# A change to a kernel

A Trainium2 kernel in Tile for eight cores. Each change is traced through the code before it is run; then its result is given, and at the end why.

## The inputs

From the reference program:

~~~python
kernel_name = 'mk_adj_resnorm_d2_adj_r2_90cfc2'
~~~

The reference program's inputs, by name, type and shape, before any split over the cores:

~~~text
x: bfloat16 [4096, 128]
adj: bfloat16 [4096, 4096]
L0_gnn_x2: bfloat16 [4096, 128]
L0_gnn_eps1: bfloat16 [1]
L0_gnn_eps2: bfloat16 [1]
L0_gnn_W1: bfloat16 [3, 128, 128]
L0_gnn_b1: bfloat16 [3, 128]
L0_gnn_W2: bfloat16 [3, 128, 128]
L0_gnn_b2: bfloat16 [3, 128]
L0_gnn_Wm: bfloat16 [128, 256]
L0_gnn_bm: bfloat16 [128]
L1_gnn_gcn_w: bfloat16 [128, 128]
L1_gnn_gcn_b: bfloat16 [128]
L1_gnn_ln_g: bfloat16 [128]
L1_gnn_ln_b: bfloat16 [128]
L1_gnn_w_in: bfloat16 [128, 512]
L1_gnn_conv_w: bfloat16 [256, 4]
L1_gnn_conv_b: bfloat16 [256]
L1_gnn_w_xp: bfloat16 [256, 40]
L1_gnn_w_dt: bfloat16 [8, 256]
L1_gnn_b_dt: bfloat16 [256]
L1_gnn_A_log: bfloat16 [256, 16]
L1_gnn_D_skip: bfloat16 [256]
L1_gnn_w_out: bfloat16 [256, 128]
~~~

## The kernel

This version passes the check below. Lines that stand in the diff are not repeated here, as marked.

~~~python
from contextlib import ExitStack
import concourse.bass as bass
from concourse import mybir
from concourse.masks import make_identity
BF = mybir.dt.bfloat16
F32 = mybir.dt.float32
AF = mybir.ActivationFunctionType
ALU = mybir.AluOpType
GROUP = [list(range(8))]
N = 4096
KB = 32
NS = 2
W = 259
OD, EV = 2, 131
EPS = 1e-5
def input_shard_spec():
    return {}
def kernel(tc, ins, outs):
    nc = tc.nc
    out = outs[0]
# ... lines 21 to 32 stand in the diff
        def mm(o, l, r, st=True, sp=True):
            nc.tensor.matmul(o, l, r, start=st, stop=sp)
# ... lines 35 to 41 stand in the diff
                nc.sync.dma_start(
# ... lines 43 to 59 stand in the diff
        ident = cst.tile([128, 128], BF, name="ident")
        make_identity(nc, ident[:])
        gd = nc.gpsimd.dma_start
        w_nat = cst.tile([128, 8, 128], BF, name="w_nat")
# ... lines 64 to 111 stand in the diff
        nc.vector.memset(epsc[:], EPS)
# ... lines 113 to 120 stand in the diff
        cas = [cst.tile([128, 514], BF, name=f"cas{i}") for i in range(4)]
        for c in cas:
            nc.vector.memset(c[:, 0:1], 0.0)
            nc.vector.memset(c[:, 513:514], 0.0)
        xs_dt = [cst.tile([128, 8, 128], BF, name=f"xsdt{j}") for j in range(NS)]
        for t in xs_dt:
# ... lines 127 to 146 stand in the diff
        rsel = cst.tile([128, 2, 4, 128], BF, name="rsel")
        a_sc = cst.tile([128, 4], F32, name="a_sc")
        lng = cst.tile([128, 2], F32, name="lng")
        dsk = cst.tile([128, 2], F32, name="dsk")
        cw = cst.tile([128, 2, 4], F32, name="cw")
        diag = cst.tile([128, 4, 2, 128], BF, name="diag")
        w_k = cst.tile([128, 4, 2, 128], BF, name="w_k")
# ... lines 154 to 203 stand in the diff
            for i, src in enumerate(srcs):
                st = wk.tile([128, 6], F32, name="st")
                nc.vector.bn_stats(st[:], src)
                nc.vector.bn_aggr(mv[:, i, :], st[:])
            lv = wk.tile([128, n, 1], F32, name="lv")
            nc.scalar.activation(lv[:], mv[:, :, 1:2], AF.Ln, bias=epsc[:])
            nc.scalar.activation(lv[:], lv[:], AF.Exp, scale=-0.5)
            for i in range(n):
                nc.vector.tensor_scalar(dsts[i], srcs[i], mv[:, i, 0:1], lv[:, i, :], ALU.subtract, ALU.mult)
        def l1_products(i, j):
# ... lines 214 to 257 stand in the diff
            pre = wk.tile([128, 128], F32, name="pre")
            nc.vector.tensor_tensor(pre[:], pl[:], xb[:, j, two, :], ALU.add)
            layer_norm([pre[:]], [x_new[:, j, two, :]])
            dst = x_all[:, j * 8:(j + 1) * 8, two, :]
            with tc.collective(replica_groups=GROUP, shared_outs=[dst], sems=1) as cc:
# ... lines 263 to 278 stand in the diff
            nc.tensor.transpose(pt[:, kb, :], src, ident[0:6, 0:6])
        for j in range(NS):
# ... lines 281 to 319 stand in the diff
            nc.vector.tensor_scalar(h[:], hn[:], lng[:, 0:1], lng[:, 1:2], ALU.mult, ALU.add)
# ... lines 321 to 326 stand in the diff
                for e in range(2):
                    mm(px[:, a, e, :], brow[:, OFF_CB + a * 128:OFF_CB + (a + 1) * 128], ones[:, 0:128], True, False)
# ... lines 329 to 445 stand in the diff
                (sem,) = cc.sems
# ... lines 447 to 452 stand in the diff
            po = ps.tile([128, 2, 128], F32, name="po", tag="c", bufs=2)
# ... lines 454 to 475 stand in the diff
~~~

## The check

Each version is built for the chip and then run in the instruction-level simulator with its race detector on. The run must end, and the outputs must be finite and agree with the reference within bounds. A version can fail by a data race, a semaphore race, a deadlock, NaN or inf, wrong values, a read of memory that it has not written, or a refusal by the build. The simulator fills memory that was never written with NaN and refuses most reads of bytes that still belong to an earlier tile. Tile gives a tile its slot at its first write; tiles of one tag take their slots in the order in which the code first writes them, while other ready work may be reordered; a deadlock over slots is found when the kernel is built.

## Change 1, to the kernel above

~~~diff
--- before.py
+++ after.py
@@ -21,12 +21,14 @@
     pid_s = nc.sync.partition_id()
     pid_v = nc.vector.partition_id()
     pid_g = nc.gpsimd.partition_id()
+    ET = mybir.EngineType
     with (
         tc.tile_pool(name="cst", bufs=1) as cst,
         tc.tile_pool(name="big", bufs=1) as big,
         tc.tile_pool(name="wk", bufs=2) as wk,
         tc.tile_pool(name="ps", bufs=1, space=bass.MemoryType.PSUM) as ps,
         ExitStack() as late,
+        tc.manual_schedule(engines={ET.PE, ET.Activation, ET.DVE, ET.Pool, ET.SP}),
     ):
         early = ExitStack()
         st1 = early.enter_context(tc.tile_pool(name="st1", bufs=1))
@@ -35,7 +37,7 @@
         nc.scalar.preload_act_table_set("natural_log_exp_and_others")
         adj = ins["adj"]
         adj_v = adj[:, :].rearrange("(b p two) k -> b two p k", p=128, two=2)
-        adj_n = [st1.tile([128, N], BF, name="adjn", bufs=3) for _ in range(2 * NS)]
+        adj_n = [st1.tile([128, N], BF, name="adjn", bufs=4) for _ in range(2 * NS)]
         def load_adj(i, pieces):
             w = N // pieces
             for c in range(pieces):
@@ -43,17 +45,21 @@
                     out=adj_n[i][:, c * w:(c + 1) * w],
                     in_=adj_v[bass.ds(pid_s + (i // 2) * 8, 1), i % 2, :, c * w:(c + 1) * w].rearrange("u p k -> (u p) k"),
                 )
+        xr = cst.tile([128, NS, 2, 128], BF, name="xr")
+        x2r = st1.tile([128, NS, 2, 128], BF, name="x2r")
+        for t, name in ((xr, "x"), (x2r, "L0_gnn_x2")):
+            for j in range(NS):
+                nc.sync.dma_start(
+                    out=t[:, j],
+                    in_=ins[name][:, :].rearrange("(b p two) f -> b p two f", p=128, two=2)[bass.ds(pid_s + j * 8, 1)].rearrange("u p two f -> (u p) two f"),
+                )
         xk = st1.tile([128, 16, 2, 128], BF, name="xk")
         x2k = st1.tile([128, 16, 2, 128], BF, name="x2k")
         halo = st1.tile([6, N], BF, name="halo")
-        xr = cst.tile([128, NS, 2, 128], BF, name="xr")
-        x_v = ins["x"][:, :].rearrange("(b p two) f -> p b two f", p=128, two=2)
         load_adj(0, 4)
-        nc.sync.dma_start(out=xk[:], in_=x_v)
-        nc.sync.dma_start(out=x2k[:], in_=ins["L0_gnn_x2"][:, :].rearrange("(b p two) f -> p b two f", p=128, two=2))
-        load_adj(1, 1)
-        load_adj(2, 1)
-        load_adj(3, 1)
+        load_adj(1, 2)
+        load_adj(2, 2)
+        load_adj(3, 2)
         wrap = nc.sync.snap((pid_s * 256 + (N - 3)) % N)
         nc.sync.dma_start(out=halo[0:3, :], in_=adj[bass.ds(wrap, 3), :])
         nc.sync.dma_start(out=halo[3:6, :], in_=adj[bass.ds(pid_s * 256 + 2045, 3), :])
@@ -64,48 +70,52 @@
         for t, name in enumerate(("L0_gnn_W1", "L0_gnn_W2")):
             gd(out=w_nat[:, 3 * t:3 * t + 3, :], in_=ins[name][:, :, :].rearrange("l o f -> o l f"))
         gd(out=w_nat[:, 6:8, :], in_=ins["L0_gnn_Wm"][:, :].rearrange("o (t f) -> o t f", t=2))
-        OFF_B1, OFF_B2, OFF_BM, OFF_GB, OFF_CB, OFF_DT = 0, 384, 768, 896, 1024, 1280
-        brow = cst.tile([128, 1536], BF, name="brow")
+        for t, src in ((xk, xr), (x2k, x2r)):
+            dst = t[:].rearrange("p (j r) two f -> p j r (two f)", j=NS)
+            with tc.collective(replica_groups=GROUP, shared_outs=[dst], sems=1) as cc:
+                (sem,) = cc.sems
+                inc = cc.remote_dma_broadcast_einops(
+                    dst, src[:].rearrange("p j two f -> p j (two f)"), remote_sem=sem, repeat="R p j f -> S p j R f")
+                cc.wait_inc(sem, inc, acquire=[dst])
+        bcol_b = cst.tile([128, 9], BF, name="bcol_b")
+        for t, name in enumerate(("L0_gnn_eps1", "L0_gnn_eps2")):
+            gd(out=bcol_b[:, 6 + t:7 + t], in_=ins[name][:].rearrange("(u o) -> u o", u=1).to_broadcast([128, 1]))
+        for t, name in enumerate(("L0_gnn_b1", "L0_gnn_b2")):
+            gd(out=bcol_b[:, 3 * t:3 * t + 3], in_=ins[name][:, :].rearrange("l o -> o l"))
+        bm_b = cst.tile([128, 128], BF, name="bm_b")
+        gd(out=bm_b[:], in_=ins["L0_gnn_bm"][:].rearrange("(u o) -> u o", u=1).to_broadcast([128, 128]))
+        gd(out=bcol_b[:, 8:9], in_=ins["L1_gnn_gcn_b"][:].rearrange("(p o) -> p o", o=1))
+        OFF_CB, OFF_DT = 0, 256
+        brow = cst.tile([128, 512], BF, name="brow")
         nc.vector.memset(brow[:], 0.0)
-        for o, n, name in ((OFF_B1, 384, "L0_gnn_b1"), (OFF_B2, 384, "L0_gnn_b2")):
-            gd(out=brow[0:1, o:o + n], in_=ins[name][:, :].rearrange("(u l) o -> u (l o)", u=1))
-        eps_b = cst.tile([128, 2], BF, name="eps_b")
-        for t, name in enumerate(("L0_gnn_eps1", "L0_gnn_eps2")):
-            gd(out=eps_b[:, t:t + 1], in_=ins[name][:].rearrange("(u o) -> u o", u=1).to_broadcast([128, 1]))
-        for j in range(NS):
-            nc.sync.dma_start(
-                out=xr[:, j, :, :],
-                in_=ins["x"][:, :].rearrange("(b p two) f -> b p two f", p=128, two=2)[bass.ds(pid_s + j * 8, 1)].rearrange("u p two f -> (u p) two f"),
-            )
-        for o, n, name in ((OFF_BM, 128, "L0_gnn_bm"), (OFF_GB, 128, "L1_gnn_gcn_b"), (OFF_CB, 256, "L1_gnn_conv_b"), (OFF_DT, 256, "L1_gnn_b_dt")):
-            gd(out=brow[0:1, o:o + n], in_=ins[name][:].rearrange("(u o) -> u o", u=1))
-        gcn_w = cst.tile([128, 128], BF, name="gcn_w")
-        gd(out=gcn_w[:], in_=ins["L1_gnn_gcn_w"][:, :])
-        lng_b = cst.tile([128, 2], BF, name="lng_b")
-        for t, name in enumerate(("L1_gnn_ln_g", "L1_gnn_ln_b")):
-            gd(out=lng_b[:, t:t + 1], in_=ins[name][:].rearrange("(p o) -> p o", o=1))
+        w_xp = cst.tile([128, 2, 40], BF, name="w_xp")
+        gd(out=w_xp[:], in_=ins["L1_gnn_w_xp"][:, :].rearrange("(a p) k -> p a k", p=128))
         w_in = cst.tile([128, 512], BF, name="w_in")
         gd(out=w_in[:], in_=ins["L1_gnn_w_in"][:, :])
+        def late_weights():
+            gd(out=cw_b[:], in_=ins["L1_gnn_conv_w"][:, :].rearrange("(a p) k -> p a k", p=128))
+            gd(out=w_dt[:], in_=ins["L1_gnn_w_dt"][:, :])
+            alog_v = ins["L1_gnn_A_log"][:, :].rearrange("(a c h d) n -> c (d n) a h", a=2, c=8, h=2)
+            for a in range(2):
+                gd(out=alog_b[:, 2 * a:2 * a + 2], in_=alog_v[bass.ds(pid_g, 1), :, a, :].rearrange("u p h -> (u p) h"))
+            for o, name in ((OFF_CB, "L1_gnn_conv_b"), (OFF_DT, "L1_gnn_b_dt")):
+                gd(out=brow[0:1, o:o + 256], in_=ins[name][:].rearrange("(u o) -> u o", u=1))
+            gd(out=gcn_w[:], in_=ins["L1_gnn_gcn_w"][:, :])
+            for t, name in enumerate(("L1_gnn_ln_g", "L1_gnn_ln_b")):
+                gd(out=lng_b[:, t:t + 1], in_=ins[name][:].rearrange("(p o) -> p o", o=1))
+            gd(out=dsk_b[:], in_=ins["L1_gnn_D_skip"][:].rearrange("(a p) -> p a", p=128))
+            gd(out=w_out[:], in_=ins["L1_gnn_w_out"][:, :].rearrange("(a p) o -> p a o", p=128))
         cw_b = cst.tile([128, 2, 4], BF, name="cw_b")
-        gd(out=cw_b[:], in_=ins["L1_gnn_conv_w"][:, :].rearrange("(a p) k -> p a k", p=128))
-        w_xp = cst.tile([128, 2, 40], BF, name="w_xp")
-        gd(out=w_xp[:], in_=ins["L1_gnn_w_xp"][:, :].rearrange("(a p) k -> p a k", p=128))
         w_dt = cst.tile([8, 256], BF, name="w_dt")
-        gd(out=w_dt[:], in_=ins["L1_gnn_w_dt"][:, :])
+        alog_b = cst.tile([128, 4], BF, name="alog_b")
+        gcn_w = cst.tile([128, 128], BF, name="gcn_w")
+        lng_b = cst.tile([128, 2], BF, name="lng_b")
         dsk_b = cst.tile([128, 2], BF, name="dsk_b")
-        gd(out=dsk_b[:], in_=ins["L1_gnn_D_skip"][:].rearrange("(a p) -> p a", p=128))
         w_out = cst.tile([128, 2, 128], BF, name="w_out")
-        gd(out=w_out[:], in_=ins["L1_gnn_w_out"][:, :].rearrange("(a p) o -> p a o", p=128))
-        alog_b = cst.tile([128, 4], BF, name="alog_b")
-        alog_v = ins["L1_gnn_A_log"][:, :].rearrange("(a c h d) n -> c (d n) a h", a=2, c=8, h=2)
-        for a in range(2):
-            gd(out=alog_b[:, 2 * a:2 * a + 2], in_=alog_v[bass.ds(pid_g, 1), :, a, :].rearrange("u p h -> (u p) h"))
-        ones = cst.tile([128, W], BF, name="ones")
+        ones = cst.tile([128, 256], BF, name="ones")
         nc.vector.memset(ones[:], 1.0)
         mean_m = cst.tile([128, 128], BF, name="mean_m")
         nc.vector.memset(mean_m[:], 1.0 / 128)
-        cen_m = cst.tile([128, 128], BF, name="cen_m")
-        nc.vector.tensor_tensor(cen_m[:], ident[:], mean_m[:], ALU.subtract)
         eighth = cst.tile([128, 128], BF, name="eighth")
         nc.vector.memset(eighth[:], 0.125)
         epsc = cst.tile([128, 1], F32, name="epsc")
@@ -113,8 +123,6 @@
         hmask = cst.tile([128, 8], F32, name="hmask")
         nc.vector.memset(hmask[:], 1.0)
         nc.vector.memset(hmask[:, 0:1], 0.0)
-        hm = cst.tile([128, 1], F32, name="hm")
-        nc.vector.tensor_copy(hm[:], hmask[:, bass.ds(pid_v, 1)])
         states = [cst.tile([128, 2 + NS * 1024], BF, name=f"state{q}") for q in range(4)]
         for q in range(4):
             nc.vector.memset(states[q][:, 0:2], 0.0)
@@ -127,20 +135,23 @@
             nc.vector.memset(t[64:128].rearrange("p r m -> p (r m)"), 0.0)
         xs_du = [cst.tile([32, 8, 256], BF, name=f"xsdu{j}") for j in range(NS)]
         bcs = [cst.tile([128, 4, 8, 128], BF, name=f"bcs{j}") for j in range(NS)]
+        hm = cst.tile([128, 1], F32, name="hm")
+        cen_m = cst.tile([128, 128], BF, name="cen_m")
         w_t = cst.tile([128, 8, 128], BF, name="w_t")
-        twoeps = cst.tile([128, 2], F32, name="twoeps")
-        xb = cst.tile([128, NS, 2, 128], F32, name="xb")
+        bcol = cst.tile([128, 9], F32, name="bcol")
+        xb = cst.tile([128, NS, 2, 128], BF, name="xb")
         def setup_l0():
-            nc.vector.tensor_scalar(twoeps[:], eps_b[:], 2.0, None, ALU.add)
+            nc.vector.tensor_copy(hm[:], hmask[:, bass.ds(pid_v, 1)])
+            nc.vector.tensor_tensor(cen_m[:], ident[:], mean_m[:], ALU.subtract)
             pt = ps.tile([128, 8, 128], BF, name="pt", tag="c", bufs=2)
             for i in range(8):
                 nc.tensor.transpose(pt[:, i, :], w_nat[:, i, :], ident[:])
             nc.scalar.copy(w_t[:], pt[:])
+        def setup_cols():
+            nc.vector.tensor_copy(bcol[:], bcol_b[:])
+            nc.vector.tensor_scalar(bcol[:, 6:8], bcol[:, 6:8], 2.0, None, ALU.add)
         def setup_res():
-            bm_ps = ps.tile([128, 128], F32, name="bm_ps", tag="c", bufs=2)
-            mm(bm_ps[:], ones[:, 0:128], brow[:, OFF_BM:OFF_BM + 128])
-            for j in range(NS):
-                nc.vector.tensor_tensor(xb[:, j], xr[:, j], bm_ps[:].unsqueeze(1).to_broadcast([128, 2, 128]), ALU.add)
+            nc.vector.tensor_tensor(xb[:], xr[:], bm_b[:].unsqueeze(1).unsqueeze(1).to_broadcast([128, NS, 2, 128]), ALU.add)
         e0 = cst.tile([128, 4, 128], BF, name="e0")
         e1 = cst.tile([128, 4, 128], BF, name="e1")
         es = cst.tile([128, 4, 128], BF, name="es")
@@ -154,50 +165,55 @@
         xdt_t = cst.tile([8, 2, 128], BF, name="xdt_t")
         w_c = cst.tile([128, 2, 256], BF, name="w_c")
         w_bc = cst.tile([128, 2, 2, 128], BF, name="w_bc")
-        def setup_l1():
-            nc.vector.tensor_copy(lng[:], lng_b[:])
-            nc.vector.tensor_copy(dsk[:], dsk_b[:])
-            nc.vector.tensor_copy(cw[:], cw_b[:])
-            for k in range(4):
-                for a in range(2):
-                    nc.vector.tensor_scalar(diag[:, k, a, :], ident[:], cw[:, a, k:k + 1], None, ALU.mult)
-            for k in range(4):
-                pk = ps.tile([128, 2, 128], F32, name="pk", tag="c", bufs=2)
-                for a in range(2):
-                    mm(pk[:, a, :], ones[:, 0:128], diag[:, k, a, :])
-                nc.vector.tensor_tensor(w_k[:, k, :, :], pk[:], w_in[:, 0:256].rearrange("p (a c) -> p a c", a=2), ALU.mult)
-            pt = ps.tile([8, 2, 128], BF, name="pt8", tag="c", bufs=2)
-            for a in range(2):
-                nc.tensor.transpose(pt[:, a, :], w_xp[:, a, 0:8], ident[:])
-            nc.vector.tensor_copy(xdt_t[:], pt[:])
-            pk = ps.tile([128, 2, 256], F32, name="pk2", tag="c", bufs=2)
-            for a in range(2):
-                mm(pk[:, a, :], xdt_t[:, a, :], w_dt[:])
-            nc.vector.tensor_copy(w_c[:], pk[:])
+        def setup_bc():
             for t in range(2):
                 for a in range(2):
                     nc.gpsimd.tensor_copy(
                         w_bc[:, a, t, :].rearrange("p (d n) -> p d n", n=16),
                         w_xp[:, a, 8 + 16 * t:24 + 16 * t].unsqueeze(1).to_broadcast([128, 8, 16]),
                     )
-        def setup_scan():
-            nc.scalar.activation(a_sc[:], alog_b[:], AF.Exp)
-            nc.vector.tensor_scalar(a_sc[:], a_sc[:], -1.0, None, ALU.mult)
+        def setup_sel():
             for t, e in ((0, e0), (1, e1)):
                 nc.gpsimd.tensor_copy(
                     e[:].rearrange("p (a h) (d n) -> p a (h d) n", a=2, n=16),
                     ident[:, 0:64].rearrange("p (a e c) -> p e a c", a=2, e=2)[:, t].unsqueeze(3).to_broadcast([128, 2, 16, 16]),
                 )
             nc.gpsimd.tensor_add(es[:], e0[:], e1[:])
-            for t, e in ((0, e0), (1, e1)):
-                pt = ps.tile([128, 4, 128], BF, name="pt", tag="c", bufs=2)
-                for q in range(4):
-                    nc.tensor.transpose(pt[:, q, :], e[:, q, :], ident[:])
-                nc.vector.tensor_copy(rsel[:, t, :, :], pt[:])
+        def setup_diag():
+            nc.vector.tensor_copy(cw[:], cw_b[:])
+            for k in range(4):
+                for a in range(2):
+                    nc.vector.tensor_scalar(diag[:, k, a, :], ident[:], cw[:, a, k:k + 1], None, ALU.mult)
+        def setup_wk(k):
+            pk = ps.tile([128, 2, 128], F32, name="pk", tag="c", bufs=2)
+            for a in range(2):
+                mm(pk[:, a, :], ones[:, 0:128], diag[:, k, a, :])
+            nc.vector.tensor_tensor(w_k[:, k, :, :], pk[:], w_in[:, 0:256].rearrange("p (a c) -> p a c", a=2), ALU.mult)
+        def setup_wc1():
+            pt = ps.tile([8, 2, 128], BF, name="pt8", tag="c", bufs=2)
+            for a in range(2):
+                nc.tensor.transpose(pt[:, a, :], w_xp[:, a, 0:8], ident[:])
+            nc.vector.tensor_copy(xdt_t[:], pt[:])
+        def setup_wc2():
+            pk = ps.tile([128, 2, 256], F32, name="pk2", tag="c", bufs=2)
+            for a in range(2):
+                mm(pk[:, a, :], xdt_t[:, a, :], w_dt[:])
+            nc.scalar.copy(w_c[:], pk[:])
+        def setup_rsel(t):
+            pt = ps.tile([128, 4, 128], BF, name="pt", tag="c", bufs=2)
+            for q in range(4):
+                nc.tensor.transpose(pt[:, q, :], (e0, e1)[t][:, q, :], ident[:])
+            nc.scalar.copy(rsel[:, t, :, :], pt[:])
+        def setup_a():
+            nc.scalar.activation(a_sc[:], alog_b[:], AF.Exp)
+            nc.vector.tensor_scalar(a_sc[:], a_sc[:], -1.0, None, ALU.mult)
+            nc.vector.tensor_copy(lng[:], lng_b[:])
+            nc.vector.tensor_copy(dsk[:], dsk_b[:])
         adj_t = big.tile([128, KB, NS * W], BF, name="adj_t")
         x_new = cst.tile([128, NS, 2, 128], BF, name="x_new")
         x_all = big.tile([128, 16, 2, 128], BF, name="x_all")
         g_ps = [ps.tile([128, W], F32, name=f"g{j}", tag=f"g{j}") for j in range(NS)]
+        ax = ps.tile([128, 2, 4, 128], F32, name="ax", tag="ax")
         def layer_norm(srcs, dsts):
             n = len(srcs)
             mv = wk.tile([128, n, 2], F32, name="mv")
@@ -214,44 +230,42 @@
             for r in range(8):
                 b, two = (i // 2) * 8 + r, i % 2
                 mm(g_ps[j][:], x_all[:, b, two, :], adj_t[:, 2 * b + two, j * W:(j + 1) * W], i == 0 and r == 0, i == 3 and r == 7)
-        def l0_tile(i):
-            j, two = i // 2, i % 2
-            c0 = j * W + (EV, OD)[two]
-            for b in range(4):
-                pt = ps.tile([128, 8, 128], BF, name="pt", tag="t", bufs=2)
-                for k in range(8):
-                    kb = b * 8 + k
-                    src = adj_n[i][:, (kb // 2) * 256:(kb // 2 + 1) * 256].rearrange("p (m two) -> p two m", two=2)[:, kb % 2, :]
-                    nc.tensor.transpose(pt[:, k, :], src, ident[:])
-                dst = adj_t[:, b * 8:(b + 1) * 8, c0:c0 + 128]
-                if b % 2:
-                    nc.scalar.copy(dst, pt[:])
-                else:
-                    nc.vector.tensor_copy(dst, pt[:])
-            ax = ps.tile([128, 2, 512], F32, name="ax", tag="ax")
-            for t, xx in enumerate((xk, x2k)):
-                for kb in range(KB):
-                    mm(ax[:, t, 0:128], xx[:, kb // 2, kb % 2, :], adj_t[:, kb, c0:c0 + 128], kb == 0, kb == KB - 1)
-            return ax
-        def l0_chain(i, ax):
+        def tcol(i):
+            return (i // 2) * W + (EV, OD)[i % 2]
+        def tr(i, b):
+            pt = ps.tile([128, 8, 128], BF, name="pt", tag="t", bufs=2)
+            for k in range(8):
+                kb = b * 8 + k
+                src = adj_n[i][:, (kb // 2) * 256:(kb // 2 + 1) * 256].rearrange("p (m two) -> p two m", two=2)[:, kb % 2, :]
+                nc.tensor.transpose(pt[:, k, :], src, ident[:])
+            dst = adj_t[:, b * 8:(b + 1) * 8, tcol(i):tcol(i) + 128]
+            if b % 2:
+                nc.scalar.copy(dst, pt[:])
+            else:
+                nc.vector.tensor_copy(dst, pt[:])
+        def prod(i, g):
+            t = g // 4
+            for kb in range((g % 4) * 8, (g % 4) * 8 + 8):
+                mm(ax[:, i % 2, t, :], (xk, x2k)[t][:, kb // 2, kb % 2, :], adj_t[:, kb, tcol(i):tcol(i) + 128], kb == 0, kb == KB - 1)
+        def l0_chain(i):
             j, two = i // 2, i % 2
             hs = []
             for t in range(2):
                 h = wk.tile([128, 128], BF, name=f"h{t}", bufs=3)
-                nc.vector.tensor_scalar(h[:], ax[:, t, 0:128], twoeps[:, t:t + 1], None, ALU.mult)
+                nc.vector.tensor_scalar(h[:], ax[:, i % 2, t, :], bcol[:, 6 + t:7 + t], None, ALU.mult)
                 hs.append(h)
+            yield
             for l in range(3):
                 for t in range(2):
                     pl = ps.tile([128, 128], F32, name="pl", tag="c", bufs=2)
-                    o = (OFF_B1, OFF_B2)[t] + l * 128
-                    mm(pl[:], brow[:, o:o + 128], ones[:, 0:128], True, False)
-                    mm(pl[:], w_t[:, 3 * t + l, :], hs[t][:], False, True)
+                    mm(pl[:], w_t[:, 3 * t + l, :], hs[t][:])
                     h = wk.tile([128, 128], BF, name=f"h{t}", bufs=3)
                     if t == 0:
-                        nc.scalar.activation(h[:], pl[:], AF.Relu)
+                        nc.scalar.activation(h[:], pl[:], AF.Relu, bias=bcol[:, 3 * t + l:3 * t + l + 1])
                     else:
-                        nc.vector.tensor_scalar(h[:], pl[:], 0.0, None, ALU.max)
+                        nc.vector.tensor_scalar(h[:], pl[:], bcol[:, 3 * t + l:3 * t + l + 1], 0.0, ALU.add, ALU.max)
                     hs[t] = h
+                yield
             pl = ps.tile([128, 128], F32, name="pl", tag="c", bufs=2)
             for t in range(2):
                 mm(pl[:], hs[t][:], w_t[:, 6 + t, :], t == 0, t == 1)
@@ -263,16 +277,51 @@
                 (sem,) = cc.sems
                 inc = cc.remote_dma_broadcast_einops(dst, x_new[:, j, two, :], remote_sem=sem, repeat="R p f -> S p R f")
                 cc.wait_inc(sem, inc, acquire=[dst])
-        ax = l0_tile(0)
+            yield
+        for b in range(4):
+            tr(0, b)
         setup_l0()
-        setup_res()
-        l0_chain(0, ax)
-        ax = l0_tile(1)
-        l0_chain(1, ax)
-        setup_l1()
-        ax = l0_tile(2)
-        l0_chain(2, ax)
-        setup_scan()
+        tr(1, 0)
+        tr(1, 1)
+        for g in range(4):
+            prod(0, g)
+        tr(1, 2)
+        prod(0, 4)
+        prod(0, 5)
+        tr(1, 3)
+        prod(0, 6)
+        prod(0, 7)
+        setup_cols()
+        late_weights()
+        fill = {
+            1: {2: setup_res, 7: setup_bc},
+            2: {0: setup_diag, 5: lambda: setup_wk(0), 6: lambda: setup_wk(1), 7: setup_sel},
+            3: {0: lambda: setup_wk(2), 1: lambda: setup_wk(3), 5: setup_wc1, 6: setup_wc2},
+        }
+        for i in range(1, 4):
+            ch = l0_chain(i - 1)
+            next(ch)
+            for g in range(8):
+                if g % 2 == 0 and i < 3:
+                    tr(i + 1, g // 2)
+                prod(i, g)
+                if g in (1, 2, 3, 5):
+                    next(ch)
+                if g in fill[i]:
+                    fill[i][g]()
+        ch = l0_chain(3)
+        next(ch)
+        l1_products(0, 0)
+        next(ch)
+        l1_products(0, 1)
+        next(ch)
+        l1_products(1, 0)
+        next(ch)
+        l1_products(1, 1)
+        next(ch)
+        setup_a()
+        setup_rsel(0)
+        setup_rsel(1)
         pt = ps.tile([128, KB, 6], BF, name="pth", tag="t", bufs=2)
         for kb in range(KB):
             src = halo[:, (kb // 2) * 256:(kb // 2 + 1) * 256].rearrange("p (m two) -> p two m", two=2)[:, kb % 2, :]
@@ -281,39 +330,44 @@
             nc.vector.tensor_copy(adj_t[:, :, j * W:j * W + 1], pt[:, :, 3 * j:3 * j + 1])
             nc.vector.tensor_copy(adj_t[:, :, j * W + 1:j * W + 2], pt[:, :, 3 * j + 2:3 * j + 3])
             nc.vector.tensor_copy(adj_t[:, :, j * W + EV - 1:j * W + EV], pt[:, :, 3 * j + 1:3 * j + 2])
-        ax = l0_tile(3)
-        l0_chain(3, ax)
+        l1_products(2, 0)
+        l1_products(2, 1)
+        l1_products(3, 0)
         early.close()
         sc = late.enter_context(tc.tile_pool(name="sc", bufs=2, reuse_waits="tile"))
-        for i in range(4):
-            l1_products(i, 0)
-            l1_products(i, 1)
         zg = cst.tile([128, NS, 2, 2, 128], BF, name="zg")
         skip = cst.tile([128, NS, 2, 2, 128], BF, name="skip")
         def silu(pz, dst):
             ev = wk.tile([128, 2, 256], F32, name="ev")
             nc.vector.tensor_scalar(ev[:], pz[:], -40.0, None, ALU.max)
+            yield
             nc.scalar.activation(ev[:], ev[:], AF.Exp, scale=-1.0)
             nc.scalar.activation(ev[:], ev[:], AF.Ln, bias=1.0)
+            yield
             nc.scalar.activation(ev[:], ev[:], AF.Exp, scale=-1.0)
+            yield
             nc.vector.tensor_tensor(dst, pz[:], ev[:], ALU.mult)
+        kept = {}
         def chain(j):
             gt = wk.tile([128, W], BF, name="gt")
             nc.scalar.copy(gt[:], g_ps[j][:])
+            yield
             ph = ps.tile([128, W], F32, name="ph", tag="c", bufs=2)
-            mm(ph[:], brow[:, OFF_GB:OFF_GB + 128], ones[:], True, False)
-            mm(ph[:], gcn_w[:], gt[:], False, True)
+            mm(ph[:], gcn_w[:], gt[:])
             hr = wk.tile([128, W], BF, name="hr")
-            nc.scalar.activation(hr[:], ph[:], AF.Relu)
+            nc.scalar.activation(hr[:], ph[:], AF.Relu, bias=bcol[:, 8:9])
+            yield
             pc = ps.tile([128, W], F32, name="pc", tag="c", bufs=2)
             mm(pc[:], cen_m[:], hr[:])
             sq = wk.tile([128, W], BF, name="sq")
             nc.scalar.activation(sq[:], pc[:], AF.Square)
+            yield
             pv = ps.tile([128, W], F32, name="pv", tag="c", bufs=2)
             mm(pv[:], mean_m[:], sq[:])
             rs = wk.tile([128, W], F32, name="rsw")
             nc.scalar.activation(rs[:], pv[:], AF.Ln, bias=epsc[:])
             nc.scalar.activation(rs[:], rs[:], AF.Exp, scale=-0.5)
+            yield
             hn = wk.tile([128, W], BF, name="hn")
             nc.vector.tensor_tensor(hn[:], pc[:], rs[:], ALU.mult)
             h = wk.tile([128, W], BF, name="hln")
@@ -321,6 +375,7 @@
             if j == 0:
                 nc.vector.tensor_scalar(h[:, 0:2], h[:, 0:2], hm[:], None, ALU.mult)
                 nc.vector.tensor_scalar(h[:, EV - 1:EV], h[:, EV - 1:EV], hm[:], None, ALU.mult)
+            yield
             taps = ((OD - 2, EV - 1, OD - 1, EV), (EV - 1, OD - 1, EV, OD))
             px = ps.tile([128, 2, 2, 128], F32, name="px", tag="c", bufs=2)
             for a in range(2):
@@ -329,117 +384,134 @@
                     for k in range(4):
                         mm(px[:, a, e, :], w_k[:, k, a, :], h[:, taps[e][k]:taps[e][k] + 128], False, k == 3)
             u = wk.tile([128, 2, 2, 128], BF, name="u")
-            silu(px[:].rearrange("p a e m -> p a (e m)"), u[:].rearrange("p a e m -> p a (e m)"))
+            yield from silu(px[:].rearrange("p a e m -> p a (e m)"), u[:].rearrange("p a e m -> p a (e m)"))
+            yield
             pd = ps.tile([128, 2, 256], F32, name="pd", tag="c", bufs=2)
             uf = u[:].rearrange("p a e m -> p a (e m)")
             for o in range(2):
                 mm(pd[:, o, :], brow[:, OFF_DT + o * 128:OFF_DT + (o + 1) * 128], ones[:, 0:256], True, False)
                 for a in range(2):
                     mm(pd[:, o, :], w_c[:, a, o * 128:(o + 1) * 128], uf[:, a, :], False, a == 1)
+            av = wk.tile([128, 2, 256], F32, name="av")
+            nc.scalar.activation(av[:], pd[:], AF.Abs)
             pbc = ps.tile([128, 2, 256], F32, name="pbc", tag="c", bufs=2)
             for t in range(2):
                 for a in range(2):
                     mm(pbc[:, t, :], w_bc[:, a, t, :], uf[:, a, :], a == 0, a == 1)
+            yield
             bcb = wk.tile([128, 4, 128], BF, name="bcb")
             nc.vector.tensor_copy(bcb[:], pbc[:].rearrange("p t (e m) -> p (t e) m", e=2))
-            av = wk.tile([128, 2, 256], F32, name="av")
-            nc.scalar.activation(av[:], pd[:], AF.Abs)
             nc.scalar.activation(av[:], av[:], AF.Exp, scale=-1.0)
+            yield
             nc.scalar.activation(av[:], av[:], AF.Ln, bias=1.0)
+            yield
             sdt = wk.tile([128, 2, 2, 128], BF, name="sdt")
             nc.vector.scalar_tensor_tensor(sdt[:].rearrange("p a e m -> p a (e m)"), pd[:], 0.0, av[:], ALU.max, ALU.add)
             sdu = wk.tile([128, 2, 2, 128], BF, name="sdu")
             nc.vector.tensor_tensor(sdu[:], sdt[:], u[:], ALU.mult)
             dt_d, du_d, bc_d = xs_dt[j][0:64, :, :], xs_du[j][:], bcs[j][:]
-            with tc.collective(replica_groups=GROUP, shared_outs=[dt_d, du_d, bc_d], sems=1) as cc:
-                (sem,) = cc.sems
-                inc = cc.remote_dma_broadcast_einops(
-                    dt_d, sdt[:].rearrange("p a e m -> p (a e) m"), remote_sem=sem,
+            with tc.collective(replica_groups=GROUP, shared_outs=[dt_d, du_d, bc_d], sems=3) as cc:
+                inc_b = cc.remote_dma_broadcast_einops(bc_d, bcb[:], remote_sem=cc.sems[2], repeat="R p g m -> S p g R m")
+                inc_t = cc.remote_dma_broadcast_einops(
+                    dt_d, sdt[:].rearrange("p a e m -> p (a e) m"), remote_sem=cc.sems[0],
                     rearrange="R (S c) g m -> S (g c) R m", sizes=dict(S=8))
-                inc += cc.remote_dma_broadcast_einops(
-                    du_d, sdu[:].rearrange("p a e m -> p a (e m)"), remote_sem=sem,
+                inc_u = cc.remote_dma_broadcast_einops(
+                    du_d, sdu[:].rearrange("p a e m -> p a (e m)"), remote_sem=cc.sems[1],
                     rearrange="R (S c) a f -> S (a c) R f", sizes=dict(S=8))
-                inc += cc.remote_dma_broadcast_einops(bc_d, bcb[:], remote_sem=sem, repeat="R p g m -> S p g R m")
-                cc.wait_inc(sem, inc, acquire=[dt_d, du_d, bc_d])
+                cc.wait_inc(cc.sems[0], inc_t, acquire=[dt_d])
+                cc.wait_inc(cc.sems[1], inc_u, acquire=[du_d])
+                cc.wait_inc(cc.sems[2], inc_b, acquire=[bc_d])
+            kept[j] = (h, u, bcb, sdu)
+            yield
+        def gate(j):
+            h, u, bcb, sdu = kept[j]
+            pr = wk.tile([128, 128], BF, name="pr")
+            nc.gpsimd.tensor_tensor(pr[:], bcb[:, 0, :], bcb[:, 2, :], ALU.mult)
+            yield
+            pcb = ps.tile([128, 128], F32, name="pcb", tag="c", bufs=2)
+            mm(pcb[:], eighth[:], pr[:])
             pz = ps.tile([128, 2, 2, 128], F32, name="pz", tag="c", bufs=2)
             for a in range(2):
                 for e in range(2):
                     c0 = (EV, OD)[e]
                     mm(pz[:, a, e, :], w_in[:, 256 + a * 128:384 + a * 128], h[:, c0:c0 + 128])
-            silu(pz[:].rearrange("p a e m -> p a (e m)"), zg[:, j].rearrange("p a e m -> p a (e m)"))
-            pr = wk.tile([128, 128], BF, name="pr")
-            nc.gpsimd.tensor_tensor(pr[:], bcb[:, 0, :], bcb[:, 2, :], ALU.mult)
-            pcb = ps.tile([128, 128], F32, name="pcb", tag="c", bufs=2)
-            mm(pcb[:], eighth[:], pr[:])
-            for a in range(2):
-                nc.gpsimd.tensor_scalar(skip[:, j, a], u[:, a], dsk[:, a:a + 1], 0.0, ALU.mult, ALU.add)
+            yield
             tcb = wk.tile([128, 2, 128], BF, name="tcb")
             nc.vector.tensor_tensor(tcb[:], sdu[:, :, 0, :], pcb[:].unsqueeze(1).to_broadcast([128, 2, 128]), ALU.mult)
-            nc.gpsimd.tensor_tensor(skip[:, j, :, 0, :], skip[:, j, :, 0, :], tcb[:], ALU.add)
-        def scan_in(j, hf, q):
+            for a in range(2):
+                nc.vector.scalar_tensor_tensor(skip[:, j, a, 0, :], u[:, a, 0, :], dsk[:, a:a + 1], tcb[:, a, :], ALU.mult, ALU.add)
+                nc.scalar.mul(skip[:, j, a, 1, :], u[:, a, 1, :], dsk[:, a:a + 1])
+            yield
+            yield from silu(pz[:].rearrange("p a e m -> p a (e m)"), zg[:, j].rearrange("p a e m -> p a (e m)"))
+            yield
+        steps = [(j, hf, q) for j in range(NS) for hf in range(2) for q in range(4)]
+        NST = len(steps)
+        live = {}
+        def s_dma(s):
+            j, hf, q = steps[s]
             r0 = 4 * hf
-            xf = xs_dt[j][:, r0:r0 + 4, :].rearrange("p r m -> p (r m)")
             ur = sc.tile([128, 4, 2, 128], BF, name="ur", bufs=4)
             nc.sync.dma_start(
                 out=ur[:].rearrange("p r e m -> p (r e m)"),
                 in_=xs_du[j][8 * q:8 * q + 8, r0:r0 + 4, :].rearrange("p r f -> p (r f)").unsqueeze(1).to_broadcast([8, 16, 1024]))
+            live[s] = dict(ur=ur)
+        def s_exp(s):
+            j, hf, q = steps[s]
+            d = live[s]
+            xf = xs_dt[j][:, 4 * hf:4 * hf + 4, :].rearrange("p r m -> p (r m)")
             pa = ps.tile([128, 2, 512], F32, name="pa", tag="ax")
             mm(pa[:, 0, :], e0[:, q, :], xf)
             mm(pa[:, 1, :], e1[:, q, :], xf)
             psm = ps.tile([128, 512], F32, name="psm", tag="g0")
             mm(psm[:], es[:, q, :], xf)
-            a01 = sc.tile([128, 2, 512], BF, name="a01")
-            nc.scalar.activation(a01[:], pa[:], AF.Exp, scale=a_sc[:, q:q + 1])
-            ap = sc.tile([128, 512], F32, name="ap")
-            nc.scalar.activation(ap[:], psm[:], AF.Exp, scale=a_sc[:, q:q + 1])
-            bb = sc.tile([128, 2, 512], BF, name="bb")
+            d["a01"] = sc.tile([128, 2, 512], BF, name="a01", bufs=3)
+            nc.scalar.activation(d["a01"][:], pa[:], AF.Exp, scale=a_sc[:, q:q + 1])
+            d["ap"] = sc.tile([128, 512], F32, name="ap", bufs=3)
+            nc.scalar.activation(d["ap"][:], psm[:], AF.Exp, scale=a_sc[:, q:q + 1])
+        def s_bb(s):
+            j, hf, q = steps[s]
+            d = live[s]
+            d["bb"] = sc.tile([128, 2, 512], BF, name="bb", bufs=3)
             nc.vector.tensor_tensor(
-                bb[:].rearrange("p e (r m) -> p e r m", r=4), ur[:].rearrange("p r e m -> p e r m"),
-                bcs[j][:, 0:2, r0:r0 + 4, :], ALU.mult)
-            w = sc.tile([128, 512], BF, name="w")
-            nc.gpsimd.tensor_tensor(w[:], bb[:, 0, :], a01[:, 1, :], ALU.mult)
-            ca = cas[q]
-            nc.gpsimd.tensor_tensor(ca[:, 1:513], bcs[j][:, 2, r0:r0 + 4, :].rearrange("p r m -> p (r m)"), a01[:, 0, :], ALU.mult)
-            return ap, bb, w, ca
-        def scan_out(j, hf, q, parts, yp):
-            ap, bb, w, ca = parts
-            pb = ps.tile([128, 512], F32, name="pb", tag="t", bufs=2)
-            mm(pb[:], ident[:], bb[:, 1, :], True, False)
-            mm(pb[:], ident[:], w[:], False, True)
+                d["bb"][:].rearrange("p e (r m) -> p e r m", r=4), d["ur"][:].rearrange("p r e m -> p e r m"),
+                bcs[j][:, 0:2, 4 * hf:4 * hf + 4, :], ALU.mult)
+        def s_pool(s):
+            j, hf, q = steps[s]
+            d = live[s]
+            d["w"] = sc.tile([128, 512], BF, name="w", bufs=3)
+            nc.gpsimd.tensor_tensor(d["w"][:], d["bb"][:, 0, :], d["a01"][:, 1, :], ALU.mult)
+            nc.gpsimd.tensor_tensor(
+                cas[q][:, 1:513], bcs[j][:, 2, 4 * hf:4 * hf + 4, :].rearrange("p r m -> p (r m)"), d["a01"][:, 0, :], ALU.mult)
+        def s_beta(s):
+            d = live[s]
+            d["pb"] = ps.tile([128, 512], F32, name="pb", tag="t", bufs=2)
+            mm(d["pb"][:], ident[:], d["bb"][:, 1, :], True, False)
+            mm(d["pb"][:], ident[:], d["w"][:], False, True)
+        def s_scan(s):
+            j, hf, q = steps[s]
+            d = live[s]
             st = states[q]
             o = (2 * j + hf) * 512
             init = 0.0 if o == 0 else st[:, o + 1:o + 2]
-            nc.vector.tensor_tensor_scan(st[:, o + 2:o + 514], ap[:], pb[:], init, ALU.mult, ALU.add)
-            y1 = sc.tile([128, 512], BF, name="y1")
+            nc.vector.tensor_tensor_scan(st[:, o + 2:o + 514], d["ap"][:], d["pb"][:], init, ALU.mult, ALU.add)
+            d["y1"] = sc.tile([128, 512], BF, name="y1")
             c1 = bcs[j][:, 3, 4 * hf:4 * hf + 4, :].rearrange("p r m -> p (r m)")
-            nc.vector.tensor_tensor(y1[:], c1, st[:, o + 2:o + 514], ALU.mult)
-            mm(yp[:], rsel[:, 1, q, :], y1[:], q == 0, False)
-            y0 = sc.tile([128, 514], BF, name="y0")
-            nc.vector.tensor_tensor(y0[:], ca[:], st[:, o:o + 514], ALU.mult)
-            mm(yp[:], rsel[:, 0, q, :], y0[:, 1:513], False, q == 3)
+            nc.vector.tensor_tensor(d["y1"][:], c1, st[:, o + 2:o + 514], ALU.mult)
+            d["y0"] = sc.tile([128, 514], BF, name="y0")
+            nc.vector.tensor_tensor(d["y0"][:], cas[q][:], st[:, o:o + 514], ALU.mult)
         ys = {}
-        yps = {}
-        def scan_steps():
-            steps = [(j, hf, q) for j in range(NS) for hf in range(2) for q in range(4)]
-            pend = []
-            for s in steps:
-                if s == (1, 0, 0):
-                    pass
-                pend.append((s, scan_in(*s)))
-                if len(pend) > 1:
-                    yield from out_step(pend.pop(0))
-            while pend:
-                yield from out_step(pend.pop(0))
-        def out_step(item):
-            (j, hf, q), parts = item
+        def s_out(s):
+            j, hf, q = steps[s]
+            d = live.pop(s)
             if q == 0:
-                yps[0] = ps.tile([128, 512], F32, name="yp", tag="g1")
-            scan_out(j, hf, q, parts, yps[0])
+                live["yp"] = ps.tile([128, 512], F32, name="yp", tag="g1")
+            yp = live["yp"]
+            mm(yp[:], rsel[:, 1, q, :], d["y1"][:], q == 0, False)
+            mm(yp[:], rsel[:, 0, q, :], d["y0"][:, 1:513], False, q == 3)
             if q == 3:
                 if hf == 0:
                     ys[j] = sc.tile([64, 8, 128], BF, name="ys")
-                nc.scalar.copy(ys[j][:, 4 * hf:4 * hf + 4, :].rearrange("p r m -> p (r m)"), yps[0][0:64, :])
-            yield (j, hf, q)
+                nc.scalar.copy(ys[j][:, 4 * hf:4 * hf + 4, :].rearrange("p r m -> p (r m)"), yp[0:64, :])
         def finish(j):
             yr = sc.tile([128, 4, 128], BF, name="yr")
             with tc.collective(replica_groups=GROUP, shared_outs=[yr[:]], sems=1) as cc:
@@ -447,6 +519,8 @@
                 inc = cc.remote_dma_broadcast_einops(
                     yr[:], ys[j][:], remote_sem=sem, rearrange="R (g c) S m -> S (R c) g m", sizes=dict(g=4))
                 cc.wait_inc(sem, inc, acquire=[yr[:]])
+            yield
+            yield
             yg = sc.tile([128, 2, 2, 128], BF, name="yg")
             nc.vector.tensor_tensor(yg[:], yr[:].rearrange("p (a e) m -> p a e m", e=2), skip[:, j], ALU.add)
             nc.vector.tensor_tensor(yg[:], yg[:], zg[:, j], ALU.mult)
@@ -454,22 +528,67 @@
             for e in range(2):
                 for a in range(2):
                     mm(po[:, e, :], yg[:, a, e, :], w_out[:, a, :], a == 0, a == 1)
+            yield
             pre = sc.tile([128, 2, 128], F32, name="pre2")
             nc.vector.tensor_tensor(pre[:], po[:], x_new[:, j], ALU.add)
             fo = sc.tile([128, 2, 128], BF, name="fo")
             layer_norm([pre[:, e, :] for e in range(2)], [fo[:, e, :] for e in range(2)])
+            yield
             fa = sc.tile([128, 8, 256], BF, name="fa")
             with tc.collective(replica_groups=GROUP, shared_outs=[fa[:]], sems=1) as cc:
                 (sem,) = cc.sems
                 inc = cc.remote_dma_broadcast_einops(fa[:], fo[:].rearrange("p e f -> p (e f)"), remote_sem=sem, repeat="R p f -> S p R f")
                 cc.wait_inc(sem, inc, acquire=[fa[:]])
-            nc.sync.dma_start(
+            nc.scalar.dma_start(
                 out=out[j * 2048:(j + 1) * 2048, :].rearrange("(r p two) f -> p r (two f)", p=128, two=2), in_=fa[:])
-        chain(0)
-        chained = finished = False
-        for j, hf, q in scan_steps():
-            if (j, hf, q) == (0, 0, 1):
-                chain(1)
-            if (j, hf, q) == (1, 0, 1):
-                finish(0)
-        finish(1)
+            yield
+        c0 = chain(0)
+        next(c0)
+        next(c0)
+        l1_products(3, 1)
+        for _ in c0:
+            pass
+        c1 = chain(1)
+        next(c1)
+        def bg_gen():
+            yield from c1
+            yield from gate(0)
+            yield from gate(1)
+        bg = bg_gen()
+        fin = iter(())
+        s_dma(0)
+        s_dma(1)
+        s_dma(2)
+        s_exp(0)
+        s_bb(0)
+        s_pool(0)
+        s_exp(1)
+        s_bb(1)
+        s_beta(0)
+        for s in range(NST):
+            if s + 3 < NST:
+                s_dma(s + 3)
+            s_scan(s)
+            if s + 2 < NST:
+                s_exp(s + 2)
+            if s + 1 < NST:
+                s_pool(s + 1)
+            next(bg, None)
+            if s + 1 < NST:
+                s_beta(s + 1)
+            if s + 2 < NST and not s + 2 in (8,):
+                s_bb(s + 2)
+            next(bg, None)
+            if s >= 8:
+                next(fin, None)
+            s_out(s)
+            if s == 7:
+                fin = finish(0)
+            if s + 2 == 8:
+                s_bb(8)
+        for _ in bg:
+            pass
+        for _ in fin:
+            pass
+        for _ in finish(1):
+            pass
~~~

### Trace

1. Hunks in order.
 - `tc.manual_schedule` over five engines: program order now binds.
 - `adjn` bufs 3→4; `xr`, `x2r` loaded per core; `xk`, `x2k` filled by two collectives.
 - Biases move from `brow` matmuls to `bcol` columns; `brow` is 512 wide; `late_weights` defers loads.
 - Setup is split into `setup_*` pieces, tag "c".
 - One `ax` tile [128,2,4,128] F32, tag "ax"; `tr`, `prod`, and `l0_chain` as a generator.
 - Main order: the `l1_products` calls move relative to the `pth` halo block.
 - `chain`, `gate`, `silu`, `finish` become generators; the gather takes three semaphores.
 - The scan is split into `s_dma`…`s_out` with lookahead; `xs_du`, `bcs`, `cas` and the tags t, ax, g0, g1 are touched.

2. PSUM. `ax` is 2·4·128·4 = 4096 bytes, two banks. With c (2), t (2), g0, g1 the total is 8 banks. `prod(i, g)` writes bank `i % 2`; its t = 1 group starts only after the t = 0 group has stopped. The Trainium skill's PSUM page says a starting matmul clears the bits of the bank and not the data, so the finished t = 0 sums survive. `l0_chain(i-1)` reads the other bank. Sound.

3. SBUF. Approximate bytes per partition: cst 78.2 K, big 41.3 K, wk 28.2 K, st1 58.4 K (four adjn of 8192, `xk`, `x2k`, `halo` of 8192 each, `x2r` 1024). That is about 206,100 of about 212,800, over 6 KiB spare. `sc` needs about 53 K in the region st1 leaves. It fits.

4. Generator counts in layer 0. `l0_chain` yields 1 + 3 + 1 = 5 times. In the loop there is one `next(ch)`, then `if g in (1, 2, 3, 5)`, four more: 5 in all, so the fifth, at g = 5, emits the x_new collective. `setup_res` at i = 1, g = 2 writes `xb` before its first read at g = 5. `setup_cols` writes `bcol` before the first chain. Each `pl` is read in the step that writes it, so tag "c" turns over. These counts agree.

5. Who writes `adj_t`, and when? The row for j spans `j * W:(j + 1) * W`, 259 columns. `tcol(i)` gives `j*W + 131` (EV) or `j*W + 2` (OD), and `tr` writes 128 columns there: 131..258 and 2..129. Columns 0, 1 and 130 of each half are left. Their only printed writers are the copies after `pth`: `adj_t[:, :, j * W:j * W + 1]`, `j * W + 1:j * W + 2` and `j * W + EV - 1:j * W + EV`.

6. Where are they read? `l1_products` uses the whole row as moving operand: `adj_t[:, 2 * b + two, j * W:(j + 1) * W]`. In the old order the halo copies preceded `l0_tile(3)`, and all eight `l1_products` calls came later. In the new order `l1_products(0, 0)`, `(0, 1)`, `(1, 0)` and `(1, 1)` run between the `next(ch)` calls of `l0_chain(3)`. Then come `setup_a`, `setup_rsel(0)`, `setup_rsel(1)`, and only then `pt = ps.tile([128, KB, 6], ...)` and the copies.

7. Could dependency tracking repair that order? For the first trip i = 0, j = 0, r = 0 the matmul reads `adj_t[:, 0, 0:259]`. No write of columns 0, 1, 130 precedes it in the code, so there is no read-after-write edge; the later copy is ordered behind the read as a write-after-read. With PE in program order, the matmul runs before the `pth` transposes, and the halo copies depend on those transposes. So on every schedule it reads bytes never written. No memset of `adj_t` stands in the printed lines, and its allocation line stands in the diff with none beside it. The simulator holds NaN there; those columns of `g_ps[0]` would go NaN too.

8. Is it harmless because the columns go unused? No: `gt` copies all of `g_ps[j]`, and `taps` use `OD - 2` = 0 and `EV - 1` = 130. `hm` only multiplies, so NaN would persist.

9. Second place, the scan lookahead. `chain` yields: gt, hr, sq, rs, h (5), silu 3 (8), after u (9), pbc (10), Exp (11), Ln (12), kept (13). `c1` has one `next` before the loop, so the collective writing `xs_du[1]` is emitted at the 12th `next(bg)`. Two per trip place that at the second one of s = 5. Yet s = 5 opens with `s_dma(8)`, and step 8 is (1, 0, 0), reading `xs_du[1]`. Nothing writes `xs_du[1]` earlier; it has no memset. This is a further read ahead of the first write, later in the run. `s_exp(8)` and `s_bb(8)` fall in s = 6, after the collective.

10. Slots in the scan, a middle trip s = 4: `s_dma(7)` needs `ur` of step 3, read by `s_bb(3)` at s = 1; `s_exp(6)` needs `ap` of step 3, read at s = 3; `s_beta(5)` needs `pb` of step 3, read at s = 3. On the last trip, s = 15, no lookahead fires. On tag "c", `po` (s = 10) finds the slot that `pcb` of gate(1) left at the 22nd `next(bg)`, same trip, earlier. `kept` holds two sets against bufs 2. `zg[:, 0]` is written at the 19th `next(bg)` (s = 9), before `finish(0)` reads it at s = 10. No slot cycle appears.

11. Weighing: two reads precede their only writers. The earlier is `l1_products(0, 0)` on halo columns 0, 1 and 130 of `adj_t`, certain on every schedule; `s_dma(8)` follows. The first symptom should be a read of never-written memory, with NaN as its consequence if the run went on. For the second read the build might object to a tile with no slot, which leaves some room for a refusal. The forecast is a failure by unwritten memory.

Verdict before the run: it reads memory that it has not written, or goes out of bounds (chance of passing: 3 in 100).

### Result

The version read memory that it had not written, or went out of bounds.

~~~text
concourse.bass_interp.WorkerFailure: Worker process crashed during simulation: 1 (exit code 1), 2 (exit code 1), 3 (exit code 1), 4 (exit code 1), 5 (exit code 1), 6 (exit code 1), 7 (exit code 1)
Worker 1 raised RuntimeError: Attempt to read data for sbuf tensor adj_t_239 (id: 66) accessed memory that's partially uninitialized
(The other workers' errors are in this exception's `raised`, and on stderr.)
~~~

## Trying a fix

Steps 5 to 7 found it: Worker 1's partially uninitialized `adj_t_239` is the row read by `l1_products(0, 0)`. The halo copies must precede `ch = l0_chain(3)`. Step 9 names the same slip for `xs_du[1]`; `s_dma(8)` must follow its collective.

~~~diff
--- before.py
+++ after.py
@@ -310,4 +310,12 @@
                 if g in fill[i]:
                     fill[i][g]()
+        pt = ps.tile([128, KB, 6], BF, name="pth", tag="t", bufs=2)
+        for kb in range(KB):
+            src = halo[:, (kb // 2) * 256:(kb // 2 + 1) * 256].rearrange("p (m two) -> p two m", two=2)[:, kb % 2, :]
+            nc.tensor.transpose(pt[:, kb, :], src, ident[0:6, 0:6])
+        for j in range(NS):
+            nc.vector.tensor_copy(adj_t[:, :, j * W:j * W + 1], pt[:, :, 3 * j:3 * j + 1])
+            nc.vector.tensor_copy(adj_t[:, :, j * W + 1:j * W + 2], pt[:, :, 3 * j + 2:3 * j + 3])
+            nc.vector.tensor_copy(adj_t[:, :, j * W + EV - 1:j * W + EV], pt[:, :, 3 * j + 1:3 * j + 2])
         ch = l0_chain(3)
         next(ch)
@@ -323,12 +331,4 @@
         setup_rsel(0)
         setup_rsel(1)
-        pt = ps.tile([128, KB, 6], BF, name="pth", tag="t", bufs=2)
-        for kb in range(KB):
-            src = halo[:, (kb // 2) * 256:(kb // 2 + 1) * 256].rearrange("p (m two) -> p two m", two=2)[:, kb % 2, :]
-            nc.tensor.transpose(pt[:, kb, :], src, ident[0:6, 0:6])
-        for j in range(NS):
-            nc.vector.tensor_copy(adj_t[:, :, j * W:j * W + 1], pt[:, :, 3 * j:3 * j + 1])
-            nc.vector.tensor_copy(adj_t[:, :, j * W + 1:j * W + 2], pt[:, :, 3 * j + 2:3 * j + 3])
-            nc.vector.tensor_copy(adj_t[:, :, j * W + EV - 1:j * W + EV], pt[:, :, 3 * j + 1:3 * j + 2])
         l1_products(2, 0)
         l1_products(2, 1)
@@ -567,5 +567,5 @@
         s_beta(0)
         for s in range(NST):
-            if s + 3 < NST:
+            if s + 3 < NST and s + 3 != 8:
                 s_dma(s + 3)
             s_scan(s)
@@ -587,4 +587,6 @@
             if s + 2 == 8:
                 s_bb(8)
+            if s + 3 == 8:
+                s_dma(8)
         for _ in bg:
             pass
~~~

The copies now fill columns 0, 1 and 130 of each row before any layer 1 product, and both slots of tag "t" have had their readers by then. `s_dma(8)` ends trip 5, after the twelfth `next(bg)` and before `s_exp(8)`; the order of `ur` tiles stays 7, 8, 9. No space is added. The remaining risk is a fault in the scan or the gather that no run has reached yet; the slot counts give no sign of one. Chance of passing: 80 in 100.

The patched version passed the check.

The run confirms the two moves together; the `s_dma(8)` move was not tested alone, and the patched version was not run on a chip. The patch cures both orders and keeps the interleaving. It shortens one lookahead: the load for step 8 is now emitted at the end of trip 5, not at its start, and still stands before the reads of its tile in trip 6. More `next(c1)` calls before the loop were another place to mend the second fault.

## Why change 1 failed

A read gets a dependency edge only from writes emitted before it; a later writer is ordered behind the read and cannot fill its bytes. This follows from tracking in program order. Before the change, every `l1_products` call and every scan load came after its writers. The same rule covers the load of step 8, whose writer is a collective inside a generator.

A chip would be harmed too, though this was not run: the matmuls would take leftover SBUF bytes into `g_ps`, and `taps` reads those columns.

The trace in hindsight. Steps 5 to 7 decided it, and they hold. The result settles that the simulator stops at the read itself. Step 7's "PE in program order" rests on the unprinted meaning of `tc.manual_schedule`; the missing edge suffices without it. Step 11's possible refusal by the build was a guess, and it did not come about: the version was built with both early reads in it, and the simulator stopped it.

The second fault, step 9, was not reached by the failing run, so no message shows it. It rests on the count of yields alone.

To carry over. When work is interleaved by moving calls or splitting functions into generators, list every column range a moved read covers and check that each range's writer is emitted earlier, including narrow edge columns written by a separate block; for lookahead loads, count the generator steps up to the writer.
